# A change to a kernel

A Trainium2 kernel in Tile. Each change is traced through the code before it is run; then its result is given, and at the end why.

## The reference

~~~python
import numpy as np
import jax
import jax.numpy as jnp
def _softmax(x, axis=-1):
    return jax.nn.softmax(x, axis=axis)
def _gelu(x):
    return jax.nn.gelu(x, approximate=True)
def _silu(x):
    return jax.nn.silu(x)
def _sigmoid(x):
    return jax.nn.sigmoid(x)
def _layernorm(x, axis=-1, eps=1e-05):
    m = jnp.mean(x, axis=axis, keepdims=True)
    v = jnp.var(x, axis=axis, keepdims=True)
    return (x - m) / jnp.sqrt(v + eps)
def _scatter_add(tgt, idx, src, axis=0):
    return tgt.at[idx].add(src)
def _segment_sum(src, seg, n):
    return jax.ops.segment_sum(src, seg, n)
kernel_name = 'mk_gnn_preln_d1_gnn_r8_49c34e'
def setup_inputs(seed: int=0):
    np.random.seed(seed)
    _w = jnp.asarray
    def _rec_inputs():
        import jax
        import jax.numpy as jnp
        _gk = jax.random.key(seed)
        x = -0.000202 + 1 * jax.random.normal(jax.random.fold_in(_gk, 1), (12500, 128), jnp.float32)
        _s = jax.random.randint(jax.random.fold_in(_gk, 2), (200000,), 0, 12500, jnp.int32)
        _d = jax.random.randint(jax.random.fold_in(_gk, 3), (200000,), 0, 12500, jnp.int32)
        _loop = jnp.arange(12500, dtype=jnp.int32)
        src = jnp.concatenate([_s, _d, _loop])
        dst = jnp.concatenate([_d, _s, _loop])
        _o = jnp.argsort(dst, stable=True)
        src = src[_o]
        dst = dst[_o]
        edge_attr_64 = 0.000155561 + 1.00019 * jax.random.normal(jax.random.fold_in(_gk, 11), (412500, 64), jnp.float32)
        return (x, src, dst, edge_attr_64)
    x, src, dst, edge_attr_64 = _rec_inputs()
    def _L0_gnn_setup():
        import jax, jax.numpy as jnp
        import numpy as np
        N_NODES, N_EDGES = (6250, 75000)
        NODE_DIM, EDGE_DIM = (128, 64)
        H, HD = (4, 32)
        key = jax.random.key(seed)
        k = jax.random.split(key, 6)
        node_features = jax.random.normal(k[0], (N_NODES, NODE_DIM), jnp.float32)
        edge_indices = jax.random.randint(k[1], (2, N_EDGES), 0, N_NODES, jnp.int32)
        edge_features = jax.random.normal(k[2], (N_EDGES, EDGE_DIM), jnp.float32)
        W_node = jax.random.normal(k[3], (H * HD, NODE_DIM), jnp.float32) / np.sqrt(NODE_DIM).astype(np.float32)
        W_edge = jax.random.normal(k[4], (H * HD, EDGE_DIM), jnp.float32) / np.sqrt(EDGE_DIM).astype(np.float32)
        a = jax.random.normal(k[5], (H, 3 * HD), jnp.float32)
        return {'node_features': node_features, 'edge_indices': edge_indices, 'edge_features': edge_features, 'W_node': W_node, 'W_edge': W_edge, 'a': a}
    _L0_gnn_all = _L0_gnn_setup()
    _L0_gnn_in = {k: v for k, v in _L0_gnn_all.items() if k in ('W_node', 'W_edge', 'a')}
    del _L0_gnn_all
    return {'x': x, 'src': src, 'dst': dst, 'edge_attr_64': edge_attr_64, 'L0_gnn_W_node': _L0_gnn_in['W_node'], 'L0_gnn_W_edge': _L0_gnn_in['W_edge'], 'L0_gnn_a': _L0_gnn_in['a']}
def reference(x, src, dst, edge_attr_64, L0_gnn_W_node, L0_gnn_W_edge, L0_gnn_a):
    import jax
    import jax.numpy as jnp
    def _L0_gnn_ref(node_features, edge_indices, edge_features, W_node, W_edge, a):
        import jax, jax.numpy as jnp
        import numpy as np
        N_NODES, N_EDGES = (6250, 75000)
        NODE_DIM, EDGE_DIM = (128, 64)
        H, HD = (4, 32)
        num_nodes = node_features.shape[0]
        num_edges = edge_indices.shape[1]
        h = (node_features @ W_node.T).reshape(num_nodes, H, HD)
        e = (edge_features @ W_edge.T).reshape(num_edges, H, HD)
        src, tgt = (edge_indices[0], edge_indices[1])
        h_src = h[src]
        h_tgt = h[tgt]
        att_in = jnp.concatenate([h_src, h_tgt, e], axis=-1)
        att = jnp.sum(att_in * a, axis=-1)
        att = jnp.where(att > 0, att, 0.2 * att)
        m = jnp.maximum(jax.ops.segment_max(att, tgt, num_segments=num_nodes), 0.0)
        ex = jnp.exp(att - m[tgt])
        ones = jnp.ones((num_edges,), node_features.dtype)
        deg = jax.ops.segment_sum(ones, tgt, num_segments=num_nodes)
        denom = jax.ops.segment_sum(ex, tgt, num_segments=num_nodes) + (num_edges - deg)[:, None] * jnp.exp(-m)
        w = ex / denom[tgt]
        h_prime = jax.ops.segment_sum(w[:, :, None] * h_src, tgt, num_segments=num_nodes)
        return h_prime.reshape(num_nodes, H * HD)
    edge_index = jnp.stack([src, dst])
    h = jnp.maximum(_layernorm(x, axis=-1), 0.0)
    x = x + _L0_gnn_ref(h, edge_index, edge_attr_64, L0_gnn_W_node, L0_gnn_W_edge, L0_gnn_a)
    return x
_drawn_inputs = setup_inputs
def setup_inputs(seed=0):
    import zlib
    import numpy as np
    out = dict(_drawn_inputs(seed))
    spreads = {}
    factors = {}
    for name, (base, spread) in spreads.items():
        noise = np.random.default_rng([zlib.crc32(name.encode()), seed]).standard_normal(out[name].shape)
        drawn = base * np.exp(spread * noise) if base else spread * noise
        out[name] = jnp.asarray(drawn.astype(out[name].dtype))
    for name, factor in factors.items():
        out[name] = (out[name] * factor).astype(out[name].dtype)
    return out
~~~

## The kernel

This version passes the check below. Parts that the changes do not touch are left out, as marked.

~~~python
from contextlib import ExitStack
import concourse.bass as bass
import concourse.tile as tile
from concourse import mybir
from concourse.bass import ds
from concourse.masks import make_identity
from concourse._compat import with_exitstack
F32 = mybir.dt.float32
BF16 = mybir.dt.bfloat16
I32 = mybir.dt.int32
U8 = mybir.dt.uint8
AF = mybir.ActivationFunctionType
OP = mybir.AluOpType
AX = mybir.AxisListType
ENG = mybir.EngineType
P = 128
N = 12500
D = 128
E = 412500
K = 64
H = 4
HD = D // H
T = 7
CE = T * P
CT = 2 * T
NCH = -(-E // CE)
LAST = -(-(E - (NCH - 1) * CE) // P)
SB = 4
CB = 2 * SB - 1
NBT = -(-NCH // CB)
# ... lines 31 to 35 left out
MC = MB * CB
W = 32
RING = 4
AHEAD = 4
EARLY = 4
NB = -(-N // P)
NQ = NB * (P // W)
# ... lines 43 to 49 stand in the diff
AW = HD + 3
HB = HD + 1
EROW = H * AW
ROW = EROW + H
RUN = 256
BUF = max(CE, MC * 2 * AW, CB * H * AW)
BANKS = 2
BIG = 2.0**100
ROWSEMS = 8
# ... lines 59 to 65 left out
SPAN = NEXT * ROW + HALFROW
BLOCK = W * 2 * SPAN + ROW
def tiles_of(c):
    return 0 if c >= NCH else T if c < NCH - 1 else LAST
# ... lines 70 to 73 left out
def merges():
    pairs = [(b, b + MB - 1) for b in range(0, NBT - ALONE, MB)]
    return pairs + [(b, b) for b in range(len(pairs) * MB, NBT)]
def merge_of(b):
    return next((i, j) for i, j in merges() if i <= b <= j)
def chunks_of(first, last):
    return chunk_of(last + 1) - chunk_of(first)
def base_of(b):
    return sum(4 * n for _, n, behind in parts() if behind < b)
def parts():
    got, b0 = [], 0
    for n in [GB] * (NB // GB - 1) + [GB - GB // 2, GB // 2]:
        last = (b0 + n) * P + 2 * W
        b = next((b for _, b in merges() if chunk_of(b + 1) * CE * N >= last * E), NBT - 1)
        got.append((b0, n, b if b0 + n < NB else NBT - 1))
        b0 += n
# ... lines 90 to 95 left out
def kernel_body(
    ctx: ExitStack,
    tc: tile.TileContext,
    x: bass.AP,
    ends: bass.AP,
    dstc: bass.AP,
    ef: bass.AP,
    w_node: bass.AP,
    w_edge: bass.AP,
    a_col: bass.AP,
    out: bass.AP,
):
    nc = tc.nc
    NG = -(-NC2 // P)
    const = ctx.enter_context(tc.tile_pool(name="const", bufs=1))
    dram = ctx.enter_context(tc.tile_pool(name="dram", bufs=1, space=bass.MemoryType.DRAM))
    padded = dram.tile([NB * P + 1, ROW], F32, name="table")
    table = padded[:NB * P, :]
    near = dram.tile([NB * P, H], F32, name="near")
# ... lines 115 to 117 left out
    ident = const.tile([P, P], F32, name="ident")
    make_identity(nc, ident)
    rsame = const.tile([P, W], F32, name="rsame")
    tsel = const.tile([P, P // W], F32, name="tsel")
    riota = const.tile([P, W], F32, name="riota")
    nc.gpsimd.iota(riota, pattern=[[1, W]], base=0, channel_multiplier=0,
                   allow_small_or_imprecise_dtypes=True)
    eps = const.tile([P, 1], F32, name="eps")
    nc.gpsimd.memset(eps, EPS)
    rcol = const.tile([P, 1], F32, name="rcol")
    pid_c = const.tile([P, 1], I32, name="pid_c")
# ... lines 129 to 138 stand in the diff
    new = const.tile([P, NC2], F32, name="new")
    shared = const.tile([P, NC2], I32, name="shared")
    q0 = shared[0:1, :]
    q_rel = shared[W:W + 1, :]
    least_b = const.tile([1, NBT, CB + 1], I32, name="least_b")
    wa3 = const.tile([P, SB, R], F32, name="wa3")
    ext = const.tile([P, NG, 2], F32, name="ext")
# ... lines 146 to 164 left out
    row_sems = [tc.alloc_semaphore(f"rows{k}") for k in range(ROWSEMS)]
    row_done = [0] * ROWSEMS
    indices = ctx.enter_context(tc.tile_pool(name="indices", bufs=AHEAD))
    opening = ctx.enter_context(tc.tile_pool(name="ring0", bufs=1))
    second = ctx.enter_context(tc.tile_pool(name="ring1", bufs=1))
    def index(b):
        t = indices.tile([P, CB, 2, T], I32, name="ends")
        nc.sync.dma_start(t.rearrange("p q w t -> p (q w t)"), ends[:, chunk_of(b) * 2 * T:(chunk_of(b) + CB) * 2 * T])
        return t
    with (
        tc.manual_schedule(),
        tc.tile_pool(name="prep3", bufs=2) as p3,
        tc.tile_pool(name="prep1", bufs=1) as p1,
        tc.tile_pool(name="prep2", bufs=2) as p2,
        tc.tile_pool(name="prep_ps1", bufs=1, space=bass.MemoryType.PSUM) as pp1,
# ... lines 180 to 191 stand in the diff
        for s in range(2):
            nc.scalar.dma_start(we[:, s, :], w_edge)
        ac = p1.tile([P, 3], F32, name="ac")
        nc.scalar.dma_start(ac, a_col)
        first = p1.tile([P, 1], F32, name="first")
        nc.scalar.activation(first, eps, AF.Sqrt)
        pid = p1.tile([P, 1], I32, name="pid")
# ... lines 199 to 209 left out
        nc.vector.memset(wall, 0.0)
        nc.vector.memset(fresh, 1)
        tn = p1.tile([P, NB, H], F32, name="tn")
        loaded = []
        def load_extents():
            for g in range(NG):
                n = min(P, NC2 - g * P)
                dch = p3.tile([P, XB, D], F32, name="xg", bufs=5).rearrange("p b d -> p (b d)")[:, :CE].bitcast(I32)
                nc.sync.dma_start(dch[:n, :], dstc[g * P:g * P + n, :])
                loaded.append(dch)
        def lines():
            t = p3.tile([P, XB, D], F32, name="xg", bufs=5).rearrange("p b d -> p (b d)")
            return t[:, :NC2], t[:, NC2:2 * NC2]
        def extent(g):
            n = min(P, NC2 - g * P)
            dch = loaded[g]
            pen = p3.tile([P, XB, ROW], F32, name="rows").rearrange("p b d -> p (b d)")[:, :CE + 1]
            rise = p3.tile([P, XB, D], F32, name="xg", bufs=5).rearrange("p b d -> p (b d)")[:, :CE - 1].bitcast(I32)
            nc.vector.memset(pen[:, ::CE], -BIG)
            nc.vector.tensor_tensor(rise[:n, :], dch[:n, 1:], dch[:n, :CE - 1], op=OP.subtract)
            nc.vector.tensor_scalar(pen[:n, 1:CE], rise[:n, :], 0.0, -BIG, op0=OP.not_equal, op1=OP.mult)
            nc.sync.dma_start(pens[g * P:g * P + n, :], pen[:n, :])
            nc.vector.tensor_reduce(ext[:n, g, 0:1], dch[:n, :], AX.X, OP.min)
            nc.vector.tensor_reduce(ext[:n, g, 1:2], rise[:n, :], AX.X, OP.min)
        class Rows:
            pass
        sizes = [XS, 2 * XS] + [XB] * ((NB - 3 * XS) // XB)
# ... lines 237 to 255 stand in the diff
                u = Rows()
                u.s, u.i0, u.m = s, i0, min(XS, n - i0)
                s.units.append(u)
            return s
        def measure(u):
            s = u.s
            for i in range(u.i0, u.i0 + u.m):
                nc.vector.bn_stats(s.stats[:, i, :, :].rearrange("p a b -> p (a b)"), s.x[:, i, :])
            if u is not s.units[-1]:
                return
            n = s.n
            tot = p2.tile([P, XB, 2], F32, name="tot", bufs=5)
            nc.vector.tensor_tensor(tot[:, :n, :], s.stats[:, :n, 0, 1:], s.stats[:, :n, 1, 1:], op=OP.add)
            dif = p2.tile([P, XB], F32, name="dif", bufs=5)
            nc.vector.tensor_tensor(dif[:, :n], s.stats[:, :n, 0, 1], s.stats[:, :n, 1, 1], op=OP.subtract)
            nc.vector.scalar_tensor_tensor(dif[:, :n], dif[:, :n], D / 4.0, dif[:, :n], op0=OP.mult, op1=OP.mult)
            nc.vector.tensor_tensor(dif[:, :n], dif[:, :n], tot[:, :n, 1], op=OP.add)
            s.mean2, s.var = tot[:, :n, 0], dif[:, :n]
            measured.append(s)
        def root(s):
            n = s.n
            s.rstd = p2.tile([P, XB], F32, name="rstd", bufs=5)
            nc.scalar.activation(s.rstd[:, :n], s.var, AF.Sqrt, bias=eps, scale=1.0 / D)
            rooted.append(s)
        def deviate(s):
            n = s.n
            nc.vector.reciprocal(s.rstd[:, :n], s.rstd[:, :n])
            s.shift = p2.tile([P, XB], F32, name="shift", bufs=5)
            nc.vector.scalar_tensor_tensor(s.shift[:, :n], s.mean2, -0.5, s.rstd[:, :n], op0=OP.mult, op1=OP.mult)
        def normalize(u):
            s = u.s
            u.hn = p2.tile([P, XS, D], F32, name="hn", bufs=3)
            for i in range(u.m):
                k = slice(u.i0 + i, u.i0 + i + 1)
                if i == XS - 1 and u.i0 < 2 * XS:
                    nc.vector.tensor_scalar(u.hn[:, i, :], s.x[:, k, :].rearrange("p b d -> p (b d)"),
                                            s.rstd[:, k], s.shift[:, k], op0=OP.mult, op1=OP.add)
                else:
                    nc.scalar.activation(u.hn[:, i, :], s.x[:, k, :].rearrange("p b d -> p (b d)"), AF.Identity,
                                         scale=s.rstd[:, k], bias=s.shift[:, k])
        def turn(u):
            pt = pps.tile([P, XS, P], F32, name="pt")
            for i in range(u.m):
                nc.tensor.transpose(pt[:, i, :], u.hn[:, i, :], ident)
            u.pt = pt
        def keep_turned(u):
            u.hT = p2.tile([P, XS, P], F32, name="hT", bufs=3)
            nc.vector.tensor_scalar(u.hT[:, :u.m, :], u.pt[:, :u.m, :], 0.0, None, op0=OP.max)
        def project(u):
            u.ph = pps.tile([P, XS, ROW], F32, name="ph")
            for i in range(u.m):
# ... lines 307 to 318 stand in the diff
            nc.vector.tensor_copy(tn[:, s.b0:s.b0 + s.n, :], s.rows[:, :s.n, EROW:])
        def keep_near():
            pn = pp1.tile([NB, H, P], F32, name="pn")
            for h in range(H):
                nc.tensor.transpose(pn[:, h, :], tn[:, :, h], ident)
# ... lines 324 to 331 stand in the diff
            if len(groups) < len(sizes):
                s = load_rows(starts[len(groups)], sizes[len(groups)])
                groups.append(s)
                units.extend(s.units)
        for _ in range(5):
            load_next()
        ahead = 8
        for u in units[:ahead - 2]:
# ... lines 340 to 349 left out
        pw = pp1.tile([P, D], F32, name="pw")
        nc.tensor.transpose(pw, wn, ident)
        wall_h = wall[:, :EROW].rearrange("p (h k) -> p h k", h=H)
        nc.vector.tensor_copy(wall_h[:, :, :HD], pw.rearrange("p (h d) -> p h d", h=H))
# ... lines 354 to 356 left out
        nc.vector.tensor_copy(wall[:, EROW:], pa[:, H:])
# ... lines 358 to 364 left out
        def chunk_ranges():
# ... lines 366 to 370 left out
            for k in range(2):
                for g in range(NG):
                    n = min(P, NC2 - g * P)
                    nc.tensor.matmul(pb[k][:, g * P:g * P + n], ext[:n, g, k:k + 1].to_broadcast([n, P]),
                                     ident[:n, :n], start=True, stop=True)
# ... lines 376 to 387 left out
            nc.vector.tensor_scalar(least_b[:, :, :CB], bi[0:1, :NBT * CB].rearrange("o (b c) -> o b c", c=CB),
# ... lines 389 to 396 left out
            later, last = lines()
            nc.vector.tensor_scalar(bl, bi, W - 1, None, op0=OP.bitwise_and)
            nc.vector.tensor_copy(last, bl)
            nc.vector.tensor_scalar(later, last, rcol, None, op0=OP.is_gt)
            yield
            nc.vector.tensor_tensor(qn, qn, later, op=OP.add)
            nc.vector.memset(new[:, 0:1], -BIG)
            nc.vector.tensor_tensor(new[:, 1:], qn[:, 1:], qn[:, :NC2 - 1], op=OP.not_equal)
            nc.vector.memset(last, 1.0)
            nc.vector.tensor_copy(last[:, :NCH - 1], new[:, 1:NCH])
            yield
            nc.vector.tensor_scalar(new[:, 1:], new[:, 1:], -BIG, None, op0=OP.mult)
# ... lines 409 to 423 stand in the diff
            for s in measured:
                root(s)
            measured.clear()
            if full:
                write(full)
            if k + 2 < len(units):
                turn(units[k + 2])
# ... lines 431 to 437 stand in the diff
                    done += 1
            if k + 2 < len(units):
                keep_turned(units[k + 2])
            if k == whole - 4:
                load_extents()
                early += [index(b) for b in range(2, AHEAD)]
            if k == whole:
                keep_near()
            if k >= whole:
                for _ in range(2):
                    next(ranges, None)
            k += 1
        for _ in ranges:
            pass
    stack = ctx.enter_context(ExitStack())
    work = stack.enter_context(tc.tile_pool(name="work", bufs=1))
    rings = [opening, second] + [stack.enter_context(tc.tile_pool(name=f"ring{k}", bufs=1)) for k in range(2, RING)]
    ps = stack.enter_context(tc.tile_pool(name="ps", bufs=1, space=bass.MemoryType.PSUM))
    bank = ps.tile([P, T * R + W + GB * 4 + MC * 2 + (LEVELS - 1) * T * CB], F32, name="exr")
# ... lines 457 to 461 left out
    z_ps = ps.tile([2 * R, CE], F32, name="z")
    sums_ps = ps.tile([P, 4 * RUN], F32, name="pa")
    wide_ps = sums_ps.rearrange("p (g c) -> p g c", g=2)[:, :, :SPAN]
    more_ps = ps.tile([P, 512], F32, name="more")
# ... lines 466 to 470 left out
    nc.scalar.copy(rows_ps, riota)
# ... lines 472 to 477 left out
    def load(s):
        c0 = s.c0
        s.eft = work.tile([P, SB, CE], F32, name="eft")
        nc.sync.dma_start(s.eft, ef[c0 * K:c0 * K + SB * P, :].rearrange("(j p) e -> p j e", p=P))
    def load_near(s):
        _, at = nc.values_load_multi_w_load_instructions(
            least_b[0:1, s.b, :s.chunks], engines=[ENG.SP], min_val=0, max_val=(NB * P - W) * NODE,
            skip_runtime_bounds_check_because="a dst is at most N, and N + W at most NB * P")
        for i, v in enumerate(at):
# ... lines 487 to 490 left out
    def spread(s):
        landed(nc.scalar, f"near{s.b}", near_sems, near_done, s.b % 2, lw[:, :, :])
        n = W * H // 2
        s.pick = pick
        if s.b == NBT - 1:
            s.pick = rings[NBT % RING].tile([P, T * CB, ROW], F32, name="hs").rearrange("p i c -> p (i c)")[
                :, :T * CB * n].rearrange("p (t q k) -> p t q k", t=T, q=CB)
        nc.scalar.copy(s.pick[:, :, :s.chunks, :], lw[:, None, :s.chunks, :n].to_broadcast([P, T, s.chunks, n]))
    def choose(s):
        nc.vector.tensor_tensor(
            away.rearrange("p (q t) -> p q t", t=T), s.ends[:, :, 1, :],
            floor[:, s.c0:s.c0 + CB, None].to_broadcast([P, CB, T]), op=OP.subtract)
# ... lines 503 to 505 left out
        for k in range(LEVELS):
            n = W * H >> (k + 1)
            bit = (bits_ps[:, k, :] if k < LEVELS - 1 else odd).rearrange("p (q t) -> p t q", t=T)[:, :, :s.chunks]
            if k:
                more = s.pick[:, :, :s.chunks, n:2 * n]
            else:
                more = lw[:, None, :s.chunks, n:].to_broadcast([P, T, s.chunks, n])
            nc.vector.copy_predicated(s.pick[:, :, :s.chunks, :n], bit[:, :, :, None].to_broadcast([P, T, s.chunks, n]), more)
# ... lines 514 to 527 stand in the diff
            hold = nc.gpsimd.memset(gate, 0.0)
            tc.add_manual_dep(hold.ins, behind.ins.name,
                              mybir.DependencyInfo(mybir.DependencyClass.Sync, mybir.DependencyReason.DATA))
        for t, q in s.tiles:
            n = rows_of(s.c0 + q, t)
            load = nc.gpsimd.indirect_dma_start(
                out=s.hs[:n, t * CB + q, :], out_offset=None, in_=table[:, :],
                in_offset=bass.IndirectOffsetOnAxis(ap=s.ends[:n, q, 0, t:t + 1], axis=0))
            if s.b == NBT - 1 and t >= EARLY:
                by_itself(load, "late", late_sems, late_done, 0)
            else:
                by_itself(load, f"rows{s.b}", row_sems, row_done, s.b % ROWSEMS)
# ... lines 540 to 544 left out
    def landed(engine, group, sems, done, k, *what):
        wait = engine.wait_ge(sems[k], done[k], synchronizes=[engine.lower_ap(w) for w in what])
        tc.declare_no_dep(wait.ins, group=group, reason="the semaphore counts these loads")
        tc.declare_fence(wait.ins, group=group)
    def load_pen(s):
        s.pen = pen_sb
        rows = pens[s.c0:s.c0 + CB, :]
        nc.sync.dma_start(s.pen[:CB * H, :], rows[:, None, :].to_broadcast([CB, H, CE + 1]))
# ... lines 553 to 555 left out
    def on_half(s, step):
        tc.declare_no_dep(step.ins, group=f"z{s.b + 1}", reason="the next batch has the other 32 partitions")
        tc.add_manual_dep(step.ins, s.made.ins.name, mybir.DependencyInfo(mybir.DependencyClass.Sync, mybir.DependencyReason.DATA))
    def begin(s):
        s.z = z_ps[s.b % 2 * R:(s.b % 2 + 1) * R, :]
        for part in (slice(0, HALF), slice(HALF, CE)):
# ... lines 562 to 565 left out
    def mark(s):
        s.hot = hot
        if s.b == NBT - 1:
# ... lines 569 to 571 left out
        dst = s.ends[:, :, 1, :]
        nc.vector.tensor_scalar(dk.rearrange("p (q t) -> p q t", t=T), dst, W - 1, None, op0=OP.bitwise_and)
        key = work.tile([P, CB * T], F32, name="key")
        nc.vector.tensor_scalar(key, away, float(W), float(W), op0=OP.is_ge, op1=OP.mult)
        nc.vector.tensor_tensor(key, key, dk, op=OP.add)
        for q0 in range(0, s.chunks, 2):
            n = min(2, s.chunks - q0)
            k = key[:, q0 * T:(q0 + n) * T].rearrange("p (q t) -> p q t", t=T)
            nc.vector.tensor_tensor(s.hot[:, :, q0:q0 + n, :].rearrange("p t q r -> p q t r"),
# ... lines 581 to 590 stand in the diff
        s.zst = work.tile([P, T, R], F32, name="zst")
        s.att = work.tile([P, BUF], F32, name="a")[:R, :CE]
        s.up = ps.tile([P, BANKS * 512], F32, name="up")[:R, :CE]
        s.m = work.tile([P, BUF], F32, name="m")[:R, :CE]
        s.both = work.tile([P, 2, T, R], F32, name="both")
    def weigh_part(s, t0, t1, before):
        zst, att, up, m, both = s.zst, s.att, s.up, s.m, s.both
        own = s.hs[:, :, :EROW].rearrange("p (t q) (h k) -> p t q h k", t=T, h=H)[:, t0:t1, :s.chunks, :, AW - 1]
# ... lines 599 to 605 left out
        for g in range(NQT):
            on_half(s, nc.vector.tensor_tensor(grouped(up, g), grouped(s.z, g),
                                               zst[g * R:(g + 1) * R, t0:t1, :], op=OP.add))
        z = s.z[:, e0:e1]
        nc.vector.tensor_scalar(att[:, e0:e1], up[:, e0:e1], 0.2, None, op0=OP.mult)
        on_half(s, nc.vector.tensor_tensor(z, up[:, e0:e1], att[:, e0:e1], op=OP.max))
        on_half(s, nc.vector.tensor_tensor_scan(up[:, e0:e1], s.pen[:, e0:e1], z, 0.0, op0=OP.add, op1=OP.max))
        mp = m[:, e0:e1]
        nc.vector.tensor_tensor_scan(mp[:, ::-1], s.pen[:, e1:e0:-1], up[:, e0:e1][:, ::-1], 0.0, op0=OP.add, op1=OP.max)
        on_half(s, nc.vector.tensor_tensor(att[:, e0:e1], z, mp, op=OP.subtract))
        for g in range(NQT):
            nc.scalar.activation(both[g * R:(g + 1) * R, 0, t0:t1, :], grouped(att, g), AF.Exp)
        if before:
            collect(before)
        for g in range(NQT):
            nc.vector.scalar_tensor_tensor(both[g * R:(g + 1) * R, 1, t0:t1, :], grouped(s.pen[:, 1:], g), -1.0 / BIG,
                                           grouped(up, g), op0=OP.mult, op1=OP.mult)
        nc.vector.transpose(ex_ps[:, t0:t1, :].rearrange("p t r -> p (t r)"),
                            both[:, 0, t0:t1, :].rearrange("p t r -> p (t r)"))
        nc.vector.transpose(zst[:, t0:t1, :].rearrange("p t r -> p (t r)"),
                            both[:, 1, t0:t1, :].rearrange("p t r -> p (t r)"))
        nc.vector.tensor_copy(own, zst[:, t0:t1, :s.chunks * H].rearrange("p t (q h) -> p t q h", h=H))
    def end_in_parts(s):
        nc.vector.memset(s.pen[:, EARLY * P:EARLY * P + 1], -BIG)
        spans = ((0, EARLY), (EARLY, T))
# ... lines 631 to 634 left out
        nc.vector.tensor_copy(breaks[:, :, 0], new[:, s.c0:s.c0 + s.chunks])
        sums = []
        def keep(i):
            nc.scalar.copy(r[:, :, 1 + i::len(spans)], sums[i])
        for i, (t0, t1) in enumerate(spans):
            if i:
                landed(nc.vector, "late", late_sems, late_done, 0, s.hs[:, EARLY * CB:, :], s.ends[:, :, :, :])
# ... lines 642 to 648 left out
            held = [min(tiles_of(s.c0 + q), t1) for q in range(s.chunks)]
# ... lines 650 to 658 left out
    def multiply(s, q, t0, t1):
        rows = s.hs[:, :, :EROW].rearrange("p (t q) (h k) -> p q t h k", q=CB, h=H)[:, q, t0:t1, :, :HB]
        nc.vector.tensor_tensor(
            rows, rows, ex_ps[:, t0:t1, q * H:(q + 1) * H, None].to_broadcast([P, t1 - t0, H, HB]), op=OP.mult)
    def add_up(s, pa, q, t0, t1):
        for t in range(t0, t1):
            for h in range(H):
                scattered[s.b] = nc.tensor.matmul(
                    pa[h * W:(h + 1) * W, q * AW:(q + 1) * AW], s.hot[:, t, q, :],
                    s.hs[:, t * CB + q, h * AW:(h + 1) * AW],
                    start=(t == t0), stop=(t == t1 - 1), tile_position=(0, h * W))
    def scatter(s):
        ex = ex_ps[:, :, :CB * H].rearrange("p t (q h) -> p t q h", h=H)
        flat = s.hs.rearrange("p i c -> p (i c)")
        for t in range(T):
            rows = s.hs[:, t * CB:(t + 1) * CB, :EROW].rearrange("p q (h k) -> p q h k", h=H)[:, :, :, :HB]
            nc.vector.tensor_tensor(rows, rows, ex[:, t, :, :, None].to_broadcast([P, CB, H, HB]), op=OP.mult)
            for g in range(2):
                at = (t * CB + g * NEXT) * ROW + g * HALFROW
# ... lines 678 to 680 left out
    def pass_on(s):
        stage = work.tile([P, 2, SPAN], F32, name="stage")
        nc.scalar.copy(stage, wide_ps)
        nc.scalar.dma_start(wide[:P * 2 * SPAN].rearrange("(p k) -> p k", p=P), stage.rearrange("p g c -> p (g c)"))
    def turn_sums(s):
        turned = work.tile([P, CB, AW], F32, name="turned")
        s.sums = turned.rearrange("p q d -> p d q")
        blocks = wide.rearrange("(q m) -> q m", q=SB)[:, :W * 2 * SPAN].rearrange("q (i k) -> i q k", i=W)
        for h in range(H):
            cut = SB if h < H // 2 else NEXT
            for g, q in ((0, slice(0, cut)), (1, slice(cut, CB))):
                at = g * (SPAN - HALFROW) + h * AW
                nc.scalar.dma_start(turned[h * W:(h + 1) * W, q, :],
                                    blocks[:, q.start - g * NEXT:q.stop - g * NEXT, at:at + AW])
    merged, scattered = {}, {}
    def collect(s):
        first, last = merge_of(s.b)
        if s.b == first:
            n = chunks_of(first, last)
            r = work.tile([P, AW * (MC + 1)], F32, name="r")
            merged[first] = r[:, :AW * (n + 1)].rearrange("p (d c) -> p d c", d=AW),
        at = 1 + s.c0 - chunk_of(first)
        nc.scalar.copy(merged[first][0][:, :, at:at + CB], s.sums)
# ... lines 704 to 714 left out
    def columns(c, k):
        _, got = nc.values_load_multi_w_load_instructions(
# ... lines 717 to 719 left out
    def merge(c0, count, r, breaks=None):
# ... lines 721 to 725 left out
        up = ps.tile([P, BANKS * 512], F32, name="up")
# ... lines 727 to 737 left out
        dif = work.tile([P, 2, MC], F32, name="dif")
# ... lines 739 to 742 left out
        scale = up[:, 512:512 + MC]
        nc.scalar.activation(scale[:, :n], dif[:, 1, :n], AF.Exp)
        nc.scalar.activation(f[:, :HD + 1, 1:n + 1], dif[:, 0, None, :n].to_broadcast([P, HD + 1, n]), AF.Exp)
        nc.vector.tensor_copy(r[:, :AW - 1, 0], carry)
        here = here_ps[:, :count, :]
        nc.vector.tensor_copy(here, lastm[:, c0:c0 + count, :])
        got = columns(c0, min(CB, count))
        part = r[:, :HD + 1, 1:n + 1]
        nc.vector.tensor_tensor(part, part, scale[:, None, :n].to_broadcast([P, HD + 1, n]), op=OP.mult)
        val = work.tile([P, CE], F32, name="up")[:, :flat].rearrange("p (d c) -> p d c", d=AW - 1)
# ... lines 753 to 757 left out
        put = up[:, :MC * 2 * AW].rearrange("p (c j d) -> p c j d", c=MC, j=2)
# ... lines 759 to 763 left out
        for i0 in range(0, count, CB):
            if i0:
                got = columns(c0 + i0, min(CB, count - i0))
            for i, v in enumerate(got):
                sums = acc[:, ds(v, 2), :]
                nc.vector.tensor_tensor(sums, sums, put[:, i0 + i, :, :], op=OP.add)
    def load_chunks(g):
        n = min(P, NC2 - g * P)
        dch = work.tile([P, CE], I32, name="up")
# ... lines 773 to 778 left out
    def count_windows():
        far = work.tile([P, NG], I32, name="far")
        nc.vector.tensor_tensor(far, ext[:, :, 1], ext[:, :, 0], op=OP.subtract)
        nc.vector.tensor_scalar(far, far, 5, None, op0=OP.arith_shift_right)
        more = work.tile([P, NG], F32, name="more")
        nc.vector.tensor_copy(more, far)
        row = more_ps[:1, :NC2]
        for g in range(NG):
            n = min(P, NC2 - g * P)
            nc.tensor.matmul(row[:, g * P:g * P + n], more[:n, g:g + 1], ident[:n, :n], start=True, stop=True)
        return row
    def add_windows(row):
        both = work.tile([1, NC2], F32, name="both")
        nc.vector.tensor_tensor(both, row, bad, op=OP.add)
        late_f = work.tile([1, 1], F32, name="late_f")
        nc.vector.tensor_reduce(late_f, both, AX.X, OP.add)
        nc.vector.tensor_copy(both, row)
        by_step = both.rearrange("p (s c) -> p s c", c=2)
# ... lines 797 to 800 left out
        need = work.tile([P, CE], F32, name="up")[0:1, :NC2]
        nc.vector.memset(need, 0.0)
        for b0, n, b in parts():
            c = chunk_of(b + 1)
            if c < NCH:
                nc.vector.memset(need[:, c:c + 1], float((b0 + n) * (P // W)))
        nc.vector.tensor_tensor(both, q0, need, op=OP.is_lt)
        more_f = work.tile([1, 1], F32, name="more_f")
        nc.vector.tensor_reduce(more_f, both, AX.X, OP.add)
        nc.vector.tensor_tensor(late_f, late_f, more_f, op=OP.add)
        nc.vector.memset(need, float(NQ))
        for b in range(NBT):
            if b == NBT - 1 or base_of(b + 1) > base_of(b):
                c = chunk_of(b + 1) - 1
                nc.vector.memset(need[:, c:c + 1], float(base_of(b) + WQ - 2))
        nc.vector.tensor_tensor(both[:, :NCH], q0[:, :NCH], need[:, :NCH], op=OP.is_gt)
        nc.vector.tensor_reduce(more_f, both[:, :NCH], AX.X, OP.add)
# ... lines 818 to 821 left out
    def by_head(what, b0, n, h):
        return what[b0 * P:b0 * P + n * W, h * HD:(h + 1) * HD].rearrange("(q i) d -> i q d", i=W)
    def of_part(b0, n):
        return min(4 * n, (N - b0 * P) // W), max(0, min(4 * n * W, N - b0 * P) % W)
    def load_part(pool, b0, n, xg=None):
        full, left = of_part(b0, n)
        if xg is None:
            xg = pool.tile([P, GB * 4, HD], F32, name="xg")
        if full < 4 * n:
            nc.vector.memset(xg[:, full:4 * n, :], 0.0)
        for h in range(H):
            nc.sync.dma_start(xg[h * W:(h + 1) * W, :full, :], by_head(x, b0, full, h))
            if left:
                nc.sync.dma_start(xg[h * W:h * W + left, full, :], x[N - left:N, h * HD:(h + 1) * HD])
        return xg
    def finish(pool, em, b0, n, sums):
        full, left = of_part(b0, n)
        xg = held_x.pop(b0, None)
        if xg is None:
            xg = load_part(pool, b0, n)
        em = em[:, :n * 4]
        nc.scalar.activation(em, sums[:, :, AW - 1], AF.Exp, scale=-1.0)
        rest = pool.tile([P, GB * 4], F32, name="rest")[:, :n * 4]
        nc.vector.tensor_scalar(rest, sums[:, :, HD + 1], -1.0, float(E), op0=OP.mult, op1=OP.add)
        nc.vector.tensor_tensor(em, em, rest, op=OP.mult)
        nc.vector.tensor_tensor(em, em, sums[:, :, HD], op=OP.add)
        nc.vector.reciprocal(em, em)
        wgt = pool.tile([P, BUF], F32, name="a")[:, :GB * 4 * HD].rearrange("p (q d) -> p q d", d=HD)
        nc.vector.tensor_tensor(wgt[:, :n * 4, :], sums[:, :, :HD], em[:, :, None].to_broadcast([P, n * 4, HD]),
                                op=OP.mult)
        part = xg[:, :n * 4, :]
        nc.vector.tensor_tensor(part, part, wgt[:, :n * 4, :], op=OP.add)
        def store():
            for h in range(H):
                engine = nc.scalar if h % 2 else nc.sync
                engine.dma_start(by_head(out, b0, full, h), xg[h * W:(h + 1) * W, :full, :])
# ... lines 858 to 910 stand in the diff
            s = batches[b] = Batch()
            s.b = b
            s.hs = None
            s.c0 = chunk_of(b)
            s.chunks = chunk_of(b + 1) - s.c0
        return batches[b]
    stores = []
    def close(s):
        first, last = merge_of(s.b)
        if s.b != last:
            return
        merge(chunk_of(first), chunks_of(first, last), *merged.pop(first))
        for b0, n, behind in parts():
            if behind == last:
                at = 4 * b0 - base_of(last)
                stores.append(finish(work, em_ps, b0, n, acc[:, at:at + 4 * n, :]))
        if last < NBT - 1 and base_of(last + 1) > base_of(last):
            shift_sums((base_of(last + 1) - base_of(last)) // 4, base_of(last + 1) // 4)
# ... lines 929 to 948 stand in the diff
            before = batches[b - 1] if 1 <= b <= NBT - ALONE else None
            soon = b >= NBT - ALONE
            if AHEAD <= b + 3 < NBT:
                batch(b + 3).ends = index(b + 3)
            load_near(batch(b + 1))
            if before and merge_of(b - 1)[1] == b - 1:
                for b0, n, behind in parts():
                    if behind == b - 1 and not held_x:
                        held_x[b0] = load_part(work, b0, n)
            if b:
                gather(batch(b + 1), scattered.get(b + 1 - RING))
            if b + 2 < NBT:
                load(batch(b + 2))
            if b + 2 < NBT:
                open_rows(batch(b + 2))
            if b == NBT - 2:
                spread(batch(b + 1))
                choose(batch(b + 1))
                mark(batch(b + 1))
            weigh(s, before)
            load_pen(batch(b + 1))
            if b < NBT - 2:
                mark(s)
            for store in stores:
                store()
# ... lines 974 to 981 stand in the diff
            if before:
                close(before)
            dch = load_chunks(b - 2) if 0 <= b - 2 < NG else None
            if b < NBT - 2:
                choose(batch(b + 1))
            if dch is not None:
                highest(b - 2, dch)
            if b == NBT - 3:
                mark(batch(b + 1))
            if b + 2 < NBT:
                begin(batch(b + 2))
            if b == 2 + NG:
                add_windows(count_windows())
            if b == 1:
                nc.scalar.copy(acc.rearrange("p q d -> p (q d)"), carry_m.to_broadcast([P, WQ * AW]))
                near_columns()
            if soon:
                for b0, n, behind in parts():
                    if behind == b and not held_x:
                        held_x[b0] = load_part(work, b0, n)
                collect(s)
                close(s)
            if b + 2 < NBT:
                clear_rows(batch(b + 2))
        s = batch(NBT - 1)
# ... lines 1007 to 1009 left out
        kept = rings[(NBT - 2) % RING].tile([P, T * CB, ROW], F32, name="hs").rearrange("p i c -> p (i c)")[
            :, :GB * D].rearrange("p (q d) -> p q d", d=HD)
        for b0, n, behind in parts():
            if behind == s.b:
                held_x[b0] = load_part(work, b0, n, kept)
# ... lines 1015 to 1018 left out
    work = stack.enter_context(tc.tile_pool(name="rest", bufs=1))
    ps = stack.enter_context(tc.tile_pool(name="rest_ps", bufs=1, space=bass.MemoryType.PSUM))
    everything = work.tile([P, NQ * AW], F32, name="everything")
    full = everything.rearrange("p (q d) -> p q d", d=AW)
    def window():
# ... lines 1024 to 1032 left out
        tn = work.tile([P, NB, H], F32, name="tn")
        nc.sync.dma_start(tn, table[:, EROW:].rearrange("(b p) h -> p b h", p=P))
        tq = work.tile([P, NQ], F32, name="tq")
        for s in range(P // W):
            ptn = ps.tile([P, NB], F32, name="pz")
            for h in range(H):
                nc.tensor.matmul(ptn[h * W:(h + 1) * W, :], ident[s * W:(s + 1) * W, s * W:(s + 1) * W],
# ... lines 1040 to 1053 left out
        lows = ps.tile([P, 512], F32, name="pz")[:1, :NC2]
        for g in range(NG):
            n = min(P, NC2 - g * P)
            nc.tensor.matmul(lows[:, g * P:g * P + n], ext[:n, g, 0:1], ident[:n, :n], start=True, stop=True)
        base = work.tile([1, NC2], F32, name="base")
        nc.vector.tensor_scalar(base, lows, -float(W), None, op0=OP.add)
        rows = [base.rearrange("p (s c) -> p s c", c=2)[:, :, c] for c in range(2)]
        for i, row in enumerate([left_row] + rows):
            nc.vector.tensor_tensor(hit, sel, row, op=OP.mult)
            nc.vector.tensor_reduce(got[:, i:i + 1], hit, AX.X, OP.add)
        nc.vector.tensor_tensor(left_row, left_row, sel, op=OP.subtract)
# ... lines 1065 to 1082 left out
        by_step = ends.rearrange("p (s c w t) -> p s c w t", c=2, w=2, t=T)
# ... lines 1084 to 1088 left out
        hs = work.tile([P, CT, ROW], F32, name="hs")
        for t in range(CT):
            nc.gpsimd.indirect_dma_start(
                out=hs[:, t, :], out_offset=None, in_=table[:, :],
                in_offset=bass.IndirectOffsetOnAxis(ap=src_w[:, t:t + 1], axis=0))
        hs4 = hs[:, :, :EROW].rearrange("p t (h k) -> p t h k", h=H)
        pst = ps.tile([P, 2], F32, name="pz")
# ... lines 1096 to 1123 left out
        nc.scalar.activation(pen, hot, AF.Identity, scale=BIG, bias=neg_big)
# ... lines 1125 to 1138 left out
        pt = ps.tile([P, 4, P], F32, name="pt")
# ... lines 1140 to 1191 left out
        t2 = ps.tile([P, 2, AW], F32, name="pt")
# ... lines 1193 to 1213 left out
        rest = work.tile([1, 1], F32, name="left")
        nc.vector.tensor_reduce(rest, left_row, AX.X, OP.max)
        done = work.tile([1, 1], I32, name="done")
        nc.vector.tensor_scalar(done, rest, 0.0, None, op0=OP.is_le)
# ... lines 1218 to 1231 left out
def kernel(x, src, dst, edge_attr_64, L0_gnn_W_node, L0_gnn_W_edge, L0_gnn_a):
# ... lines 1233 to 1235 left out
    def padded(v, fill):
        full = np.full((NC2 * CE,) + v.shape[1:], fill, v.dtype)
# ... lines 1238 to 1261 left out
~~~

## The check

Each version is built for the chip and then run in the instruction-level simulator with its race detector on. The run must end, and the outputs must be finite and agree with the reference within bounds. A version can fail by a data race, a semaphore race, a deadlock, NaN or inf, wrong values, a read of memory that it has not written, or a refusal by the build. The simulator fills memory that was never written with NaN and refuses most reads of bytes that still belong to an earlier tile. Tile gives a tile its slot at its first write; tiles of one tag take their slots in the order in which the code first writes them, while other ready work may be reordered; a deadlock over slots is found when the kernel is built.

## Change 1, to the kernel above

~~~diff
--- before.py
+++ after.py
@@ -43,7 +43,6 @@
 GB = 7
 XB = 9
 LOOSE = 1
-RAW = (T * CB, 2 * XB)
 XS = 3
 R = 2 * SB * H
 NQT = P // R
@@ -129,10 +128,6 @@
     nc.gpsimd.iota(pid_c, pattern=[[0, 1]], base=0, channel_multiplier=1)
     floor = const.tile([P, NC2], F32, name="floor")
     acc = const.tile([P, WQ, AW], F32, name="acc")
-    spared = [0]
-    def spare(n):
-        spared[0] += n
-        return acc.rearrange("p q d -> p (q d)")[:, spared[0] - n:spared[0]]
     wall = const.tile([P, ROW], F32, name="wall")
     fresh = const.tile([P, 1], I32, name="fresh")
     lastm = const.tile([P, NC2, 2], U8, name="lastm")
@@ -180,12 +175,6 @@
         tc.tile_pool(name="prep_ps", bufs=2, space=bass.MemoryType.PSUM) as pps,
     ):
         early = [index(b) for b in range(2)]
-        raw = [opening.tile([P, T * CB, ROW], F32, name="hs"), second.tile([P, T * CB, ROW], F32, name="hs")]
-        for k, n in enumerate(RAW):
-            for i in range(n):
-                nc.gpsimd.indirect_dma_start(
-                    out=raw[k][:, i, :D], out_offset=None, in_=x[:, :],
-                    in_offset=bass.IndirectOffsetOnAxis(ap=early[k][:, i % CB, 0, i // CB:i // CB + 1], axis=0))
         wn = p1.tile([P, D], F32, name="wn")
         nc.scalar.dma_start(wn, w_node)
         we = p1.tile([P, 2, K], F32, name="we")
@@ -237,19 +226,15 @@
         sizes += [2 * XS, NB - sum(sizes) - 2 * XS]
         def load_rows(b0, n):
             s = Rows()
-            s.b0, s.n, s.raw = b0, n, b0 >= NB
-            if s.raw:
-                s.rows = raw[0][:, b0 - NB:b0 - NB + n, :]
-                s.x = s.rows[:, :, :D]
-            else:
-                full = min(n, (N - b0 * P) // P)
-                s.x = p3.tile([P, XB, D], F32, name="xg", bufs=5)
-                nc.sync.dma_start(s.x[:, :full, :],
-                                  x[b0 * P:(b0 + full) * P, :].rearrange("(b p) d -> p b d", p=P))
-                if full < n:
-                    nc.vector.memset(s.x[:, full, :], 0.0)
-                    rest = N - (b0 + full) * P
-                    nc.sync.dma_start(s.x[:rest, full, :], x[(b0 + full) * P:N, :])
+            s.b0, s.n = b0, n
+            full = min(n, (N - b0 * P) // P)
+            s.x = p3.tile([P, XB, D], F32, name="xg", bufs=5)
+            nc.sync.dma_start(s.x[:, :full, :],
+                              x[b0 * P:(b0 + full) * P, :].rearrange("(b p) d -> p b d", p=P))
+            if full < n:
+                nc.vector.memset(s.x[:, full, :], 0.0)
+                rest = N - (b0 + full) * P
+                nc.sync.dma_start(s.x[:rest, full, :], x[(b0 + full) * P:N, :])
             s.stats = p2.tile([P, XB, 2, 3], F32, name="stats", bufs=5)
             s.units = []
             for i0 in range(0, n, XS):
@@ -307,12 +292,12 @@
                 nc.tensor.matmul(u.ph[:, i, :], u.hT[:, i, :], wall, start=True, stop=True)
         def keep_rows(u):
             s = u.s
-            if u is s.units[0] and not s.raw:
+            if u is s.units[0]:
                 s.rows = p3.tile([P, XB, ROW], F32, name="rows")
             rows = s.rows[:, u.i0:u.i0 + u.m, :]
             nc.scalar.copy(rows, u.ph[:, :u.m, :])
             nc.vector.memset(rows[:, :, :EROW].rearrange("p b (h k) -> p b h k", h=H)[:, :, :, HD:HD + 2], 1.0)
-            return s if u is s.units[-1] and not s.raw else None
+            return s if u is s.units[-1] else None
         def write(s):
             nc.scalar.dma_start(table[s.b0 * P:(s.b0 + s.n) * P, :].rearrange("(b p) c -> p b c", p=P),
                                 s.rows[:, :s.n, :])
@@ -324,8 +309,6 @@
             turned = p1.tile([NB, P, H], F32, name="turned")
             nc.scalar.copy(turned.rearrange("b p h -> b h p"), pn)
             nc.sync.dma_start(near.rearrange("(b p) h -> b (p h)", p=P), turned.rearrange("b p h -> b (p h)"))
-        tables = len(sizes)
-        sizes += [min(XB, RAW[0] - i) for i in range(0, RAW[0], XB)]
         starts = [sum(sizes[:i]) for i in range(len(sizes))]
         groups, units, measured, rooted = [], [], [], []
         def load_next():
@@ -409,15 +392,15 @@
             nc.vector.tensor_tensor(lastm[:, :, 1], last, later, op=OP.mult)
             nc.vector.tensor_tensor(lastm[:, :, 0], last, lastm[:, :, 1], op=OP.subtract)
         ranges = chunk_ranges()
-        whole = sum(-(-n // XS) for n in sizes[:tables])
+        whole = sum(-(-n // XS) for n in sizes)
         done = ahead - 2
         full = None
         k = -2
-        while k < len(units):
+        while k <= len(units):
             for s in rooted:
                 deviate(s)
             rooted.clear()
-            if 0 <= k:
+            if 0 <= k < whole:
                 project(units[k])
             if k + 2 < len(units):
                 normalize(units[k + 2])
@@ -431,7 +414,7 @@
                 u = units[k + 2]
                 if u is u.s.units[-1]:
                     load_next()
-            full = keep_rows(units[k]) if 0 <= k else None
+            full = keep_rows(units[k]) if 0 <= k < whole else None
             for _ in range(1 if k < whole - 4 else 3):
                 if done < min(k + ahead + 1, len(units)) and (done < whole or k >= whole - 4):
                     measure(units[done])
@@ -514,14 +497,14 @@
     def open_rows(s):
         if s.hs is not None:
             return
-        s.hs = raw[s.b] if s.b < 2 else rings[s.b % RING].tile([P, T * CB, ROW], F32, name="hs")
+        s.hs = rings[s.b % RING].tile([P, T * CB, ROW], F32, name="hs")
     def clear_rows(s):
         s.tiles = []
         for t in range(T):
             for q in range(s.chunks):
                 if t >= tiles_of(s.c0 + q) or rows_of(s.c0 + q, t) < P:
                     nc.vector.memset(s.hs[:, t * CB + q, :], 0.0)
-                if t < tiles_of(s.c0 + q) and t * CB + q >= (RAW[s.b] if s.b < 2 else 0):
+                if t < tiles_of(s.c0 + q):
                     s.tiles.append((t, q))
     def gather(s, behind=None):
         if behind is not None:
@@ -581,10 +564,9 @@
                                     rows_ps[:, None, None, :].to_broadcast([P, n, T, W]),
                                     k[:, :, :, None].to_broadcast([P, n, T, W]), op=OP.is_equal)
     def weigh(s, before):
-        if s.b:
-            last = EARLY * CB if s.b == NBT - 1 else T * CB
-            landed(nc.vector, f"rows{s.b}", row_sems, row_done, s.b % ROWSEMS,
-                   s.hs[:, RAW[1] if s.b == 1 else 0:last, :], *([s.ends[:, :, :, :]] if s.b < NBT - 1 else []))
+        last = EARLY * CB if s.b == NBT - 1 else T * CB
+        landed(nc.vector, f"rows{s.b}", row_sems, row_done, s.b % ROWSEMS,
+               s.hs[:, :last, :], *([s.ends[:, :, :, :]] if s.b < NBT - 1 else []))
         open_weights(s)
         weigh_part(s, 0, EARLY if s.b == NBT - 1 else T, before)
     def open_weights(s):
@@ -858,53 +840,6 @@
                 if left:
                     engine.dma_start(out[N - left:N, h * HD:(h + 1) * HD], xg[h * W:h * W + left, full, :])
         return store
-    def measure_late(s):
-        n = RAW[1]
-        s.x = s.hs[:, :n, :D]
-        stats = spare(n * 6).rearrange("p (i a b) -> p i a b", i=n, a=2)
-        for i in range(n):
-            nc.vector.bn_stats(stats[:, i, :, :].rearrange("p a b -> p (a b)"), s.x[:, i, :])
-        tot = spare(n * 2).rearrange("p (i a) -> p i a", a=2)
-        nc.vector.tensor_tensor(tot, stats[:, :, 0, 1:], stats[:, :, 1, 1:], op=OP.add)
-        dif = spare(n)
-        nc.vector.tensor_tensor(dif, stats[:, :, 0, 1], stats[:, :, 1, 1], op=OP.subtract)
-        nc.vector.scalar_tensor_tensor(dif, dif, D / 4.0, dif, op0=OP.mult, op1=OP.mult)
-        nc.vector.tensor_tensor(dif, dif, tot[:, :, 1], op=OP.add)
-        s.rstd = spare(n)
-        nc.scalar.activation(s.rstd, dif, AF.Sqrt, bias=eps, scale=1.0 / D)
-        s.mean2 = tot[:, :, 0]
-    def rows_late(s):
-        n = RAW[1]
-        nc.vector.reciprocal(s.rstd, s.rstd)
-        shift = spare(n)
-        nc.vector.scalar_tensor_tensor(shift, s.mean2, -0.5, s.rstd, op0=OP.mult, op1=OP.mult)
-        both = ps.tile([P, BANKS * 512], F32, name="up")
-        more = more_ps
-        turned = {}
-        rooms = [(spare(XS * D), spare(XS * P)) for _ in range(2)]
-        for u in range(n // XS + 1):
-            if u * XS < n:
-                hn = rooms[u % 2][0].rearrange("p (i d) -> p i d", d=D)
-                for i in range(XS):
-                    k = slice(u * XS + i, u * XS + i + 1)
-                    if i == XS - 1:
-                        nc.vector.tensor_scalar(hn[:, i, :], s.x[:, k, :].rearrange("p b d -> p (b d)"),
-                                                s.rstd[:, k], shift[:, k], op0=OP.mult, op1=OP.add)
-                    else:
-                        nc.scalar.activation(hn[:, i, :], s.x[:, k, :].rearrange("p b d -> p (b d)"), AF.Identity,
-                                             scale=s.rstd[:, k], bias=shift[:, k])
-                pt = (more if u % 2 else both)[:, :XS * P]
-                for i in range(XS):
-                    nc.tensor.transpose(pt[:, i * P:(i + 1) * P], hn[:, i, :], ident)
-                turned[u] = rooms[u % 2][1]
-                nc.vector.tensor_scalar(turned[u], pt, 0.0, None, op0=OP.max)
-            if u:
-                ph = both[:, 512:512 + XS * ROW].rearrange("p (i c) -> p i c", c=ROW)
-                for i in range(XS):
-                    nc.tensor.matmul(ph[:, i, :], turned[u - 1][:, i * P:(i + 1) * P], wall, start=True, stop=True)
-                rows = s.hs[:, (u - 1) * XS:u * XS, :]
-                nc.scalar.copy(rows, ph)
-                nc.vector.memset(rows[:, :, :EROW].rearrange("p b (h k) -> p b h k", h=H)[:, :, :, HD:HD + 2], 1.0)
     batches = {}
     def batch(b):
         if b not in batches:
@@ -929,20 +864,19 @@
     with tc.manual_schedule():
         for k in range(AHEAD):
             batch(k).ends = early[k]
+        for k in range(3):
+            open_rows(batch(k))
+        for k in range(2):
+            clear_rows(batch(k))
+            gather(batch(k))
         load_near(batch(0))
-        batch(0).hs = raw[0]
         load_pen(batch(0))
         load(batch(0))
-        open_rows(batch(2))
-        open_rows(batch(1))
-        clear_rows(batch(1))
-        gather(batch(1))
         begin(batch(0))
         load(batch(1))
         spread(batch(0))
         choose(batch(0))
         begin(batch(1))
-        measure_late(batch(1))
         for b in range(NBT - 1):
             s = batch(b)
             batches.pop(b - 2, None)
@@ -974,8 +908,6 @@
             stores.clear()
             scatter(s)
             pass_on(s)
-            if b == 0:
-                rows_late(batch(1))
             if b < NBT - 2:
                 spread(batch(b + 1))
             turn_sums(s)
~~~

### Trace

1. The diff, hunk by hunk.
 - `RAW` goes (formerly 49 and 18 row tiles made on chip), and so does `spare`, which carved scratch out of `acc`.
 - Prep: the two early "hs" tiles of `opening` and `second`, and the indirect loads from `x` into them, go.
 - `load_rows`: only the path through pool tag "xg" (5 slots) stays.
 - `keep_rows`: "rows" is always allocated and the group is always returned.
 - `sizes` has no raw groups; `whole` sums all sizes; the loop runs to `k <= len(units)`, with guards on `project` and `keep_rows`.
 - `open_rows` takes `rings[s.b % RING]` for every batch; `clear_rows` lists every tile.
 - `weigh`: `landed` now runs for b = 0 too, and over all of batch 1.
 - `measure_late` and `rows_late` go (scratch in `acc`, PSUM "up" and `more_ps`).
 - Prologue: three `open_rows`, then `clear_rows` and `gather` for batches 0 and 1.

2. Group sizes. N = 12500 gives NB = 98. `sizes` is [3, 6], then nine 9s (sum 90), then 6 and 98 - 90 - 6 = 2: 13 groups. Units are 1 + 2 + 27 + 2 + 1 = 33, so `whole` = 33. The loop bound reads the growing `units`. Five groups are loaded first and one more whenever a group's last unit is turned, so the list stays ahead and ends at 33. The last trip is k = 33.

3. Is the last group still written to the table? Unit 32 is projected at k = 32, and `keep_rows(units[32])` returns its group in the same trip. At k = 33, `if full: write(full)` stores it. `project` and `keep_rows` are both guarded by `0 <= k < whole`, so `units[33]` is never indexed. Without the extended bound this write would be lost; `while k <= len(units)` closes it.

4. Does `keep_near` see all of `tn`? The copy into `tn` is within `write`. At k = 33 `write(full)` comes before `if k == whole: keep_near()`, so blocks 96 and 97 are in `tn` before the transpose. The order holds.

5. Statistics order. `done` starts at 6 and one unit is measured per trip, so unit u is measured at k = u - 8. A group ending at unit L is rooted at L - 7 and deviated at L - 6. Its first unit, at lowest L - 2, is normalized at k = L - 4. For unit 32, a group by itself: measured at k = 24, rooted at 25, deviated at 26, normalized at 30. From k = 29 up to three measures per trip are allowed, but `min(k + ahead + 1, len(units))` stops at 33. No unit is read before its `rstd` exists.

6. Slots of "xg" in the tail. The thirteen groups are tiles 1 to 13. NC2 is not printed; NCH = 461 suggests four extent groups. At k = 29 `load_extents` makes tiles 14 to 17, taking over the slots of tiles 9 to 12. Tile 12 is group 11 (units 30 and 31), whose last reader is `normalize(units[31])`, already emitted at k = 29. The first `rise` is tile 18 over tile 13 (unit 32, normalized at k = 30). The next `rise` takes the slot of the first `dch`, whose last reductions are in the preceding `extent`. Could a slot wait on a later instruction? Each old tile's last use comes earlier in code, so no cycle arises.

7. Slots of "rows" (2). Group 12's rows take group 10's slot, written out long before. The first `pen` takes group 11's slot, stored at k = 32, and the second takes group 12's, stored at k = 33. Ranges advance after that write in the same trip, and the rest in `for _ in ranges`. The body at lines 366-370 is left out, but it cannot start before k = 33. Losing the interleaved raw units only moves work later.

8. Prologue gathers. `open_rows(batch(0))` gives a tile of `opening`, and batch 1 gets `second`. Both pools exist from before prep and hold nothing else before these gathers in the printed lines, so no earlier tenant lies under the gathers. Batch 2 takes a ring of `stack`, as before. `clear_rows` sets `s.tiles` before `gather` reads it: 7 × 7 = 49 tiles for full chunks. Each load writes `s.hs[:n, t * CB + q, :]`, all ROW columns, at n = 128. All 49 slots are covered, so nothing is left as NaN.

9. Are the table rows complete and ordered before these reads? `keep_rows` copies the whole ROW from `ph` and sets the two ones columns; all 98 blocks are stored in prep. Every gather stands after that code and names `table`, the same DRAM tile. The body of `by_itself` is left out; the old prologue already gathered tiles 18 to 48 of batch 1 through it, against the same writes, so the added loads meet the same dependency form. The Trainium skill's DMA page requires a completion semaphore wait between a writing DMA and a reading one; that edge comes from the tracked table tile.

10. Semaphore counts. Batch 0 uses `row_sems[0]`, formerly first used by batch 8, and batch 1 uses `row_sems[1]`. If `by_itself` adds 16 per load, batch 0 brings `row_done[0]` to 784 and batch 8 to 1568. Can batch 8's increments satisfy batch 0's wait? Gather 8 is issued at b = 7 and, through `scattered.get(4)`, behind batch 4's matmul. That is long after `landed` in `weigh(0)`. Two groups are never in flight on one semaphore.

11. Reads of `hs` and reuse of `ends` for batch 0. `spread` and `choose` read `lw`, `floor` and `ends`, not `hs`. The first printed reads of `hs` are in `weigh_part`, after `landed(... s.hs[:, :last, :], ...)` with last = 49. `index(4)` overwrites batch 0's `ends` slot at b = 1. The fence at b = 0 includes `s.ends[:, :, :, :]` because 0 < NBT - 1, so the gathers' index reads are finished before that overwrite. Likewise batch 4 takes the `opening` slot, and its gather at b = 3 is held behind `scattered[0]`.

12. What did the removed blocks write that someone needs? `acc` was scratch there; its real start is the copy of `carry_m` at b == 1, still present. `more_ps` is written by the matmuls of `count_windows` before `add_windows` reads `row`. "up" is newly tiled in `open_weights` and `merge`. The old raw tiles were read only by removed code. `s.raw`, `tables`, `RAW` and `spare` have no printed user left.

13. Values. Batches 0 and 1 now take rows computed by `normalize`, `turn` and `project`, like all other batches, so the arithmetic is the same. Space: no tile grows.

14. Weighing. The riskiest new access is batch 0's fence-less gather into `opening`, followed by `weigh(0)`; the unconditional `landed` with the full `hs` and `ends` ranges closes it. The second risk, the dropped last table write, is closed by the k = 33 trip. The remainder is the unseen body of `by_itself` and the left-out lines around the prep loop. The forecast is that the version passes.

Verdict before the run: it passes the check (chance of passing: 91 in 100).

### Result

The version passed the check. It also gave the right result on a Trainium2 chip.

## Why change 1 passed

A near version produced NaN or inf:

~~~text
NonfiniteError: table_60 has 288 nan elements, 1.5625% of the runs that the gather moves
~~~

From that version to this one:

~~~diff
--- before.py
+++ after.py
@@ -397,9 +397,9 @@
         full = None
         k = -2
-        while k < len(units):
+        while k <= len(units):
             for s in rooted:
                 deviate(s)
             rooted.clear()
-            if 0 <= k:
+            if 0 <= k < whole:
                 project(units[k])
             if k + 2 < len(units):
@@ -415,5 +415,5 @@
                 if u is u.s.units[-1]:
                     load_next()
-            full = keep_rows(units[k]) if 0 <= k else None
+            full = keep_rows(units[k]) if 0 <= k < whole else None
             for _ in range(1 if k < whole - 4 else 3):
                 if done < min(k + ahead + 1, len(units)) and (done < whole or k >= whole - 4):
~~~

The riskiest place is the end of the prep loop. `keep_rows(units[k])` hands a finished group back, and `if full: write(full)` stores it only one trip later. In the kernel before the change, the `raw` groups added 17 units after the 33 table units, so that later trip always existed.

With them gone, unit 32 is the last. Its group holds blocks 96 and 97, table rows 12288 to 12543. `while k <= len(units)` adds trip k = 33, where that group is written. The guards `0 <= k < whole` keep `units[33]` from being indexed there.

The near version stops after k = 32, so those rows are never stored. A gather then reads them as the simulator's NaN fill. The message fits: ROW is 4 · 35 + 4 = 144, so 288 elements are two rows, and two of a gather's 128 rows are 1.5625%. Rows 12288 to 12499 are 212 of 12500 nodes, about two in 128.

The near version also never reaches `if k == whole: keep_near()`, so `near` stays unwritten too. The message names only the table. The deciding rule, that a group needs a trip after its last unit, comes from the code; the NaN fill comes from the check's rules.

The trace in hindsight. Step 3 decided it: it placed the last table write in trip k = 33 and said that without the extended bound "this write would be lost", which the near version's message confirms. Step 4 tied `keep_near` to the same trip, without saying that it would vanish as well.

Step 12 is false where it says "The old raw tiles were read only by removed code". They were the `hs` of batches 0 and 1, read by the kept `weigh_part` and `scatter` paths; the new `open_rows` tiles replace them.

Steps 9 and 10 rested on the unseen body of `by_itself`, step 7 on the left-out start of `chunk_ranges`, and step 6 on a guessed count of extent groups. The pass found no fault in these places, but does not confirm the details.

To carry over. When trailing work is removed from a software-pipelined loop, check that the last item still gets the trip in which its delayed store runs, and that steps keyed to that trip number are still reached.
